# DLRM tower in raw Bass: finer-grained start of the first table lookup, weight splits interleaved with bank copies, and a reordered last tile

A Trainium2 kernel in raw Bass, reviewed for correctness before it was run.

## The reference

~~~python
import numpy as np
import jax
import jax.numpy as jnp
def _softmax(x, axis=-1):
    return jax.nn.softmax(x, axis=axis)
def _gelu(x):
    return jax.nn.gelu(x, approximate=True)
def _silu(x):
    return jax.nn.silu(x)
def _sigmoid(x):
    return jax.nn.sigmoid(x)
def _layernorm(x, axis=-1, eps=1e-05):
    m = jnp.mean(x, axis=axis, keepdims=True)
    v = jnp.var(x, axis=axis, keepdims=True)
    return (x - m) / jnp.sqrt(v + eps)
def _scatter_add(tgt, idx, src, axis=0):
    return tgt.at[idx].add(src)
def _segment_sum(src, seg, n):
    return jax.ops.segment_sum(src, seg, n)
kernel_name = 'mk_dlrm_tower_d1_rec_r8_d074cc'
def setup_inputs(seed: int=0):
    np.random.seed(seed)
    _w = jnp.asarray
    def _rec_inputs():
        import jax
        import jax.numpy as jnp
        _tk = jax.random.key(seed)
        ids = jnp.stack([jax.random.randint(jax.random.fold_in(_tk, 200 + f), (512,), 0, v, jnp.int32) for f, v in enumerate([125000, 12500, 1250, 1000, 1000, 1000, 12500, 1000, 1000, 1250, 1000, 12500, 1250, 1250, 12500, 12500, 1250, 1250, 12500, 12500, 1000, 1250, 12500, 1250, 1000, 1000])], axis=1)
        tbl_0 = 0.05 * jax.random.normal(jax.random.fold_in(_tk, 500 + 0), (125000, 128), jnp.float32)
        tbl_1 = 0.05 * jax.random.normal(jax.random.fold_in(_tk, 500 + 1), (12500, 128), jnp.float32)
        tbl_2 = 0.05 * jax.random.normal(jax.random.fold_in(_tk, 500 + 2), (1250, 128), jnp.float32)
        tbl_3 = 0.05 * jax.random.normal(jax.random.fold_in(_tk, 500 + 3), (1000, 128), jnp.float32)
        tbl_4 = 0.05 * jax.random.normal(jax.random.fold_in(_tk, 500 + 4), (1000, 128), jnp.float32)
        tbl_5 = 0.05 * jax.random.normal(jax.random.fold_in(_tk, 500 + 5), (1000, 128), jnp.float32)
        tbl_6 = 0.05 * jax.random.normal(jax.random.fold_in(_tk, 500 + 6), (12500, 128), jnp.float32)
        tbl_7 = 0.05 * jax.random.normal(jax.random.fold_in(_tk, 500 + 7), (1000, 128), jnp.float32)
        tbl_8 = 0.05 * jax.random.normal(jax.random.fold_in(_tk, 500 + 8), (1000, 128), jnp.float32)
        tbl_9 = 0.05 * jax.random.normal(jax.random.fold_in(_tk, 500 + 9), (1250, 128), jnp.float32)
        tbl_10 = 0.05 * jax.random.normal(jax.random.fold_in(_tk, 500 + 10), (1000, 128), jnp.float32)
        tbl_11 = 0.05 * jax.random.normal(jax.random.fold_in(_tk, 500 + 11), (12500, 128), jnp.float32)
        tbl_12 = 0.05 * jax.random.normal(jax.random.fold_in(_tk, 500 + 12), (1250, 128), jnp.float32)
        tbl_13 = 0.05 * jax.random.normal(jax.random.fold_in(_tk, 500 + 13), (1250, 128), jnp.float32)
        tbl_14 = 0.05 * jax.random.normal(jax.random.fold_in(_tk, 500 + 14), (12500, 128), jnp.float32)
        tbl_15 = 0.05 * jax.random.normal(jax.random.fold_in(_tk, 500 + 15), (12500, 128), jnp.float32)
        tbl_16 = 0.05 * jax.random.normal(jax.random.fold_in(_tk, 500 + 16), (1250, 128), jnp.float32)
        tbl_17 = 0.05 * jax.random.normal(jax.random.fold_in(_tk, 500 + 17), (1250, 128), jnp.float32)
        tbl_18 = 0.05 * jax.random.normal(jax.random.fold_in(_tk, 500 + 18), (12500, 128), jnp.float32)
        tbl_19 = 0.05 * jax.random.normal(jax.random.fold_in(_tk, 500 + 19), (12500, 128), jnp.float32)
        tbl_20 = 0.05 * jax.random.normal(jax.random.fold_in(_tk, 500 + 20), (1000, 128), jnp.float32)
        tbl_21 = 0.05 * jax.random.normal(jax.random.fold_in(_tk, 500 + 21), (1250, 128), jnp.float32)
        tbl_22 = 0.05 * jax.random.normal(jax.random.fold_in(_tk, 500 + 22), (12500, 128), jnp.float32)
        tbl_23 = 0.05 * jax.random.normal(jax.random.fold_in(_tk, 500 + 23), (1250, 128), jnp.float32)
        tbl_24 = 0.05 * jax.random.normal(jax.random.fold_in(_tk, 500 + 24), (1000, 128), jnp.float32)
        tbl_25 = 0.05 * jax.random.normal(jax.random.fold_in(_tk, 500 + 25), (1000, 128), jnp.float32)
        _rk = jax.random.fold_in(_tk, 7)
        r_bottom_output = -0.000520686 + 1.00062 * jax.random.normal(jax.random.fold_in(_rk, 101), (512, 128), jnp.float32)
        W_top1 = 0.0456912 * jax.random.normal(jax.random.fold_in(_tk, 801), (479, 512), jnp.float32)
        W_top2 = 0.0441942 * jax.random.normal(jax.random.fold_in(_tk, 802), (512, 256), jnp.float32)
        W_top3 = 0.0625 * jax.random.normal(jax.random.fold_in(_tk, 803), (256, 1), jnp.float32)
        b_top1 = jnp.zeros((512,), jnp.float32)
        b_top2 = jnp.zeros((256,), jnp.float32)
        return (r_bottom_output, ids, tbl_0, tbl_1, tbl_2, tbl_3, tbl_4, tbl_5, tbl_6, tbl_7, tbl_8, tbl_9, tbl_10, tbl_11, tbl_12, tbl_13, tbl_14, tbl_15, tbl_16, tbl_17, tbl_18, tbl_19, tbl_20, tbl_21, tbl_22, tbl_23, tbl_24, tbl_25, W_top1, b_top1, W_top2, b_top2, W_top3)
    r_bottom_output, ids, tbl_0, tbl_1, tbl_2, tbl_3, tbl_4, tbl_5, tbl_6, tbl_7, tbl_8, tbl_9, tbl_10, tbl_11, tbl_12, tbl_13, tbl_14, tbl_15, tbl_16, tbl_17, tbl_18, tbl_19, tbl_20, tbl_21, tbl_22, tbl_23, tbl_24, tbl_25, W_top1, b_top1, W_top2, b_top2, W_top3 = _rec_inputs()
    def _L0_rec_setup():
        import jax, jax.numpy as jnp
        import numpy as np
        NUM_FEATURES = 27
        _TRIU_I, _TRIU_J = np.triu_indices(NUM_FEATURES, k=1)
        key = jax.random.key(seed)
        k1, k2 = jax.random.split(key)
        bottom_output = jax.random.normal(k1, (2048, 128), dtype=jnp.float32)
        embeddings = jax.random.normal(k2, (2048, 26, 128), dtype=jnp.float32)
        return {'bottom_output': bottom_output, 'embeddings': embeddings}
    _L0_rec_all = _L0_rec_setup()
    _L0_rec_in = {k: v for k, v in _L0_rec_all.items() if k in ()}
    del _L0_rec_all
    return {'r_bottom_output': r_bottom_output, 'ids': ids, 'tbl_0': tbl_0, 'tbl_1': tbl_1, 'tbl_2': tbl_2, 'tbl_3': tbl_3, 'tbl_4': tbl_4, 'tbl_5': tbl_5, 'tbl_6': tbl_6, 'tbl_7': tbl_7, 'tbl_8': tbl_8, 'tbl_9': tbl_9, 'tbl_10': tbl_10, 'tbl_11': tbl_11, 'tbl_12': tbl_12, 'tbl_13': tbl_13, 'tbl_14': tbl_14, 'tbl_15': tbl_15, 'tbl_16': tbl_16, 'tbl_17': tbl_17, 'tbl_18': tbl_18, 'tbl_19': tbl_19, 'tbl_20': tbl_20, 'tbl_21': tbl_21, 'tbl_22': tbl_22, 'tbl_23': tbl_23, 'tbl_24': tbl_24, 'tbl_25': tbl_25, 'W_top1': W_top1, 'b_top1': b_top1, 'W_top2': W_top2, 'b_top2': b_top2, 'W_top3': W_top3}
def reference(r_bottom_output, ids, tbl_0, tbl_1, tbl_2, tbl_3, tbl_4, tbl_5, tbl_6, tbl_7, tbl_8, tbl_9, tbl_10, tbl_11, tbl_12, tbl_13, tbl_14, tbl_15, tbl_16, tbl_17, tbl_18, tbl_19, tbl_20, tbl_21, tbl_22, tbl_23, tbl_24, tbl_25, W_top1, b_top1, W_top2, b_top2, W_top3):
    import jax
    import jax.numpy as jnp
    def _L0_rec_ref(bottom_output, embeddings):
        import jax, jax.numpy as jnp
        import numpy as np
        NUM_FEATURES = 27
        _TRIU_I, _TRIU_J = np.triu_indices(NUM_FEATURES, k=1)
        all_emb = jnp.concatenate([bottom_output[:, None, :], embeddings], axis=1)
        gram = jnp.einsum('bfd,bgd->bfg', all_emb, all_emb)
        return gram[:, _TRIU_I, _TRIU_J]
    e = jnp.stack([tbl_0[ids[:, 0]], tbl_1[ids[:, 1]], tbl_2[ids[:, 2]], tbl_3[ids[:, 3]], tbl_4[ids[:, 4]], tbl_5[ids[:, 5]], tbl_6[ids[:, 6]], tbl_7[ids[:, 7]], tbl_8[ids[:, 8]], tbl_9[ids[:, 9]], tbl_10[ids[:, 10]], tbl_11[ids[:, 11]], tbl_12[ids[:, 12]], tbl_13[ids[:, 13]], tbl_14[ids[:, 14]], tbl_15[ids[:, 15]], tbl_16[ids[:, 16]], tbl_17[ids[:, 17]], tbl_18[ids[:, 18]], tbl_19[ids[:, 19]], tbl_20[ids[:, 20]], tbl_21[ids[:, 21]], tbl_22[ids[:, 22]], tbl_23[ids[:, 23]], tbl_24[ids[:, 24]], tbl_25[ids[:, 25]]], axis=1)
    z = _L0_rec_ref(r_bottom_output, e)
    z = z.reshape(z.shape[0], -1)
    h = jnp.concatenate([z, r_bottom_output], axis=1)
    h = jnp.maximum(h @ W_top1 + b_top1, 0.0)
    h = jnp.maximum(h @ W_top2 + b_top2, 0.0)
    y = h @ W_top3
    return y
_drawn_inputs = setup_inputs
def setup_inputs(seed=0):
    import zlib
    import numpy as np
    out = dict(_drawn_inputs(seed))
    spreads = {'b_top1': (0.0, 0.1), 'b_top2': (0.0, 0.1)}
    factors = {}
    for name, (base, spread) in spreads.items():
        noise = np.random.default_rng([zlib.crc32(name.encode()), seed]).standard_normal(out[name].shape)
        drawn = base * np.exp(spread * noise) if base else spread * noise
        out[name] = jnp.asarray(drawn.astype(out[name].dtype))
    for name, factor in factors.items():
        out[name] = (out[name] * factor).astype(out[name].dtype)
    return out
~~~

## The kernel before

This version passed the check below.

~~~python
import concourse.bass as bass
from concourse import mybir
from contextlib import ExitStack
B = 512
D = 128
TABLES = 26
FEATURES = TABLES + 1
TILES = B // 128
LAST = TILES - 1
GROUPS = 32
BANK_GROUPS = GROUPS // 2
ROWS = COLS = FEATURES - 1
KTILES = 4
FIRST = FEATURES - 4 * KTILES
MOVES = [
    (range(7, 11), 0, 10, 0, 14),
    (range(3, 7), 0, 6, 0, 24),
    (range(1, 3), 0, 2, 0, 30)]
BIAS_QUADRANT, BIAS_ROW = 3, 31
H1_AFTER = 2
N1, N2 = 512, 256
K2 = N1 // 128
LOOKED_UP = [3, 4, 5, 7, 8, 10, 20, 24, 25]
LOOKED = len(LOOKED_UP)
VOCAB = 1000
VP = 125
VK = VOCAB // VP
FIRST_CHUNKS = 2
RING = 3
HOT_RING = 14
CHUNKS = KTILES + 1 + 2
CHUNK_RING = 2 * RING
SLOT_TABLE = [None] + LOOKED_UP + [f for f in range(TABLES) if f not in LOOKED_UP]
def dve_tiles(i):
    return VK - 1 - i % 2
def act_tiles_before(i):
    return i * VK - sum(dve_tiles(j) for j in range(i))
BANKS = [range(max(end - 4, LOOKED + 1), end) for end in range(FEATURES, LOOKED + 1, -4)][::-1]
def tower(nc, bottom, ids, hot_ids, tables, w1, w2, b2, w3, out):
    fp32, fp32r, i32 = mybir.dt.float32, mybir.dt.float32r, mybir.dt.int32
    ALU, ACT = mybir.AluOpType, mybir.ActivationFunctionType
    ctx = ExitStack()
    with ctx:
        def sb(name, shape, dt=fp32):
            return ctx.enter_context(nc.sbuf_tensor(name, shape, dt))
        def pb(name, shape):
            return ctx.enter_context(nc.psum_tensor(name, shape, fp32))
        def sem(name):
            return ctx.enter_context(nc.semaphore(name))
        idx = sb("idx", [128, TILES * TABLES], i32)
        hot = sb("hot", [VP, RING, B], i32)
        row0 = sb("row0", [VP, 1], i32)
        row0f = sb("row0f", [VP, 1])
        minus_k = sb("minus_k", [VP, 2])
        tab = sb("tab", [128, RING, VK, D])
        tab_hi = sb("tab_hi", [VP, 2, VK, D], fp32r)
        tab_lo = sb("tab_lo", [VP, 2, VK, D], fp32r)
        square = sb("square", [VP, B])
        onehot = sb("onehot", [VP, HOT_RING, B], fp32r)
        bot = sb("bot", [128, TILES, D])
        emb = sb("emb", [128, 2, TABLES - LOOKED, D])
        embT = sb("embT", [128, TILES, 128, FEATURES])
        bot_hi = sb("bot_hi", [128, TILES, 128], fp32r)
        bot_lo = sb("bot_lo", [128, TILES, 128], fp32r)
        prod = sb("prod", [128, KTILES, 128])
        stage = sb("stage", [FIRST - 1, FIRST - 1, 128])
        prod_hi = sb("prod_hi", [128, KTILES, 128], fp32r)
        prod_lo = sb("prod_lo", [128, KTILES, 128], fp32r)
        w_hi = sb("w_hi", [128, CHUNKS, N1], fp32r)
        w_lo = sb("w_lo", [128, CHUNKS, N1], fp32r)
        b2s = sb("b2s", [1, N2])
        w3s = sb("w3s", [128, N2])
        b2_hi = sb("b2_hi", [1, N2], fp32r)
        b2_lo = sb("b2_lo", [1, N2], fp32r)
        ones = sb("ones", [128, 128])
        ones_r = sb("ones_r", [1, 128], fp32r)
        ident = sb("ident", [128, 128])
        h1 = sb("h1", [128, N1])
        h1T_hi = sb("h1T_hi", [128, K2, 128], fp32r)
        h1T_lo = sb("h1T_lo", [128, K2, 128], fp32r)
        h2w = sb("h2w", [128, N2])
        y = sb("y", [128, TILES])
        pT = [pb(f"pT{i}", [128, 512]) for i in range(2)]
        pG = [pb(f"pG{i}", [128, 2, 512]) for i in range(2)]
        pH1 = pb("pH1", [128, N1])
        pH2 = pb("pH2", [128, N2])
        s_ids = sem("s_ids")
        s_hotids = [sem(f"s_hotids{i}") for i in range(LOOKED)]
        s_tab = [sem(f"s_tab{i}") for i in range(LOOKED)]
        s_bot = sem("s_bot")
        s_w = [sem(f"s_w{c}") for c in range(CHUNKS)]
        s_small = sem("s_small")
        s_b2 = sem("s_b2")
        s_ident0 = sem("s_ident0")
        s_ident = sem("s_ident")
        s_row0 = sem("s_row0")
        s_row0f = sem("s_row0f")
        s_rel = sem("s_rel")
        s_ones = sem("s_ones")
        s_prod1 = sem("s_prod1")
        s_row = [[sem(f"s_row{t}_{k}") for k in range(len(BANKS))] for t in range(TILES)]
        s_tabhi = sem("s_tabhi")
        s_tablo = sem("s_tablo")
        s_hotv = sem("s_hotv")
        s_sq = sem("s_sq")
        s_hota = sem("s_hota")
        s_look = sem("s_look")
        s_lookc = sem("s_lookc")
        s_bank = sem("s_bank")
        s_bankv = sem("s_bankv")
        s_banka = sem("s_banka")
        s_bothi = sem("s_bothi")
        s_botlo = sem("s_botlo")
        s_whi = sem("s_whi")
        s_wlo = sem("s_wlo")
        s_gram = sem("s_gram")
        s_gv = sem("s_gv")
        s_ga = sem("s_ga")
        s_stv = sem("s_stv")
        s_sta = sem("s_sta")
        s_moved = sem("s_moved")
        s_phi = sem("s_phi")
        s_plo = sem("s_plo")
        s_l1 = sem("s_l1")
        s_h1 = sem("s_h1")
        s_h1p = sem("s_h1p")
        s_h1hi = sem("s_h1hi")
        s_h1lo = sem("s_h1lo")
        s_l2 = sem("s_l2")
        s_y = sem("s_y")
        s_out = sem("s_out")
        block = ctx.enter_context(nc.Block())
        w1_hi, w1_lo = w_hi[:, 0:KTILES + 1, :], w_lo[:, 0:KTILES + 1, :]
        w2_hi, w2_lo = (w[:, KTILES + 1:, :].rearrange("p c (k n) -> p (c k) n", n=N2) for w in (w_hi, w_lo))
        def bank_slots(t, i):
            slots = BANKS[i]
            return embT[:, t, :, slots[0]:slots[-1] + 1].rearrange("d p f -> d f p")
        def bank(t, i):
            return pT[(t * len(BANKS) + i) % 2][:, 0:128 * len(BANKS[i])].rearrange(
                "d (f p) -> d f p", p=128)
        def hot_rows(i, k):
            return onehot[:, (i * VK + k) % HOT_RING, :]
        def wait_hot_free(engine, i, k):
            if i * VK + k >= HOT_RING:
                engine.wait_ge(s_look, i * VK + k - HOT_RING + 1)
        def chunk(c):
            table = (LOOKED + (c % CHUNK_RING) // 2) % RING
            return tab[:, table, VK // 2 * (c % 2):VK // 2 * (c % 2 + 1), :].rearrange("p k d -> p (k d)")
        def even(t, i):
            return (t * len(BANKS) + i) % 2 == 0
        def gram_blocks(t):
            return pG[t % 2][:, :, 0:BANK_GROUPS * COLS].rearrange("p b (i c) -> p b i c", c=COLS)
        def h1_turned(t, half):
            return pG[t % 2][:, half, 0:256].rearrange("p (k b) -> p k b", b=128)
        def copy_first(copy, blocks, quadrants):
            n = FIRST - 1
            for s in quadrants:
                last = copy(stage[:, :, s::4].rearrange("p k (b i) -> p b i k", b=2),
                            blocks[32 * s:32 * s + n, :, :, 0:n])
            return last
        def copy_columns(copy, blocks, quadrants):
            for s in quadrants:
                for j in range(4):
                    first = FIRST + 4 * j
                    rows = first + 3
                    last = copy(prod[32 * j:32 * j + rows, :, s::4].rearrange("p k (b i) -> p b i k", b=2),
                                blocks[32 * s:32 * s + rows, :, :, first - 1:first + 3])
            return last
        @block.sync
        def _(sp):
            def load_lookup(i):
                if i >= RING:
                    sp.wait_ge(s_look, (i - RING + 1) * VK)
                sp.dma_start(hot[:, i % RING, :], hot_ids[i:i + 1, :].broadcast_to([VP, B])).then_inc(s_hotids[i], 16)
                sp.dma_start(tab[0:VP, i % RING, :, :], tables[LOOKED_UP[i]].rearrange(
                    "(p k) d -> p k d", k=VK)).then_inc(s_tab[i], 16)
            def load_weights(c):
                if c < CHUNK_RING:
                    sp.wait_ge(s_look, (LOOKED - RING + c // 2 + 1) * VK)
                else:
                    sp.wait_ge(s_wlo, c - CHUNK_RING + 1)
                if c <= KTILES:
                    dst, src = chunk(c), w1[:, c, :]
                else:
                    dst = chunk(c).rearrange("p (k n) -> p k n", n=N2)
                    src = w2.rearrange("(k p) n -> p k n", p=128)[:, 2 * (c - KTILES - 1):2 * (c - KTILES), :]
                sp.dma_start(dst, src).then_inc(s_w[c], 16)
            sp.dma_start(idx[:, :], ids.rearrange("(p t) f -> p (t f)", t=TILES)).then_inc(s_ids, 16)
            for k in (0, VK // 2):
                sp.dma_start(tab[0:VP, 0, k:k + VK // 2, :], tables[LOOKED_UP[0]].rearrange(
                    "(p k) d -> p k d", k=VK)[:, k:k + VK // 2, :]).then_inc(s_tab[0], 16)
            sp.dma_start(bot[:, :, :], bottom.rearrange("(p t) d -> p t d", t=TILES)).then_inc(s_bot, 16)
            load_lookup(1)
            load_lookup(2)
            sp.dma_start(b2s[:, :], b2.unsqueeze(0)).then_inc(s_small, 16)
            sp.dma_start(w3s[:, :], w3.rearrange("n o -> o n").broadcast_to([128, N2])).then_inc(s_small, 16)
            for i in range(RING, LOOKED):
                load_lookup(i)
            for c in range(CHUNKS):
                load_weights(c)
            for t in range(TILES):
                sp.wait_ge(s_stv, t + 1)
                sp.wait_ge(s_sta, t + 1)
                if t > 0:
                    sp.wait_ge(s_phi, t)
                    sp.wait_ge(s_plo, t)
                for columns, f0, f1, j, row in MOVES:
                    sp.dma_start(prod[32 * j + row:32 * j + row + f1 - f0, 0:len(columns), :],
                                 stage[f0:f1, columns[0] - 1:columns[-1]:columns.step, :]).then_inc(s_moved, 16)
            sp.wait_ge(s_y, TILES)
            sp.dma_start(out.rearrange("(p t) o -> p (t o)", t=TILES), y[:, :]).then_inc(s_out, 16)
            sp.wait_ge(s_out, 16)
        @block.gpsimd
        def _(pool):
            nc.gpsimd.iota(row0[:, :], [[0, 1]], base=0, channel_multiplier=VK).then_inc(s_row0, 1)
            nc.gpsimd.memset(ident[:, :], 0.0).then_inc(s_ident0, 1)
            pool.wait_ge(s_ident0, 1)
            nc.gpsimd.affine_select(out=ident[:, :], in_=ident[:, :], compare_op=ALU.not_equal, fill=1.0,
                                    base=0, pattern=[[-1, 128]], channel_multiplier=1).then_inc(s_ident, 1)
            pool.wait_ge(s_ids, 16)
            for t in range(TILES):
                for i, slots in enumerate(BANKS):
                    if t >= 2:
                        pool.wait_ge(s_bank, 1 + (t - 2) * len(BANKS) + i + 1)
                    for g in slots:
                        f = SLOT_TABLE[g]
                        c = t * TABLES + f
                        nc.gpsimd.indirect_dma_start(
                            out=emb[:, t % 2, g - LOOKED - 1, :], out_offset=None, in_=tables[f],
                            in_offset=bass.IndirectOffsetOnAxis(ap=idx[:, c:c + 1], axis=0),
                        ).then_inc(s_row[t][i], 16)
        @block.vector
        def _(dve):
            def copy_bank(t, i):
                if even(t, i):
                    dve.wait_ge(s_bank, 1 + t * len(BANKS) + i + 1)
                    nc.vector.tensor_copy(bank_slots(t, i), bank(t, i)).then_inc(s_bankv, 1)
            def subtract(lo, whole, hi):
                return nc.vector.tensor_tensor(lo, whole, hi, ALU.subtract)
            def low_products(t):
                if t > 0:
                    dve.wait_ge(s_l1, t)
                dve.wait_ge(s_gv, t + 1)
                dve.wait_ge(s_phi, t + 1)
                subtract(prod_lo[:, :, :], prod[:, :, :], prod_hi[:, :, :]).then_inc(s_plo, 1)
            def copy_gram(t):
                dve.wait_ge(s_gram, t + 1)
                if t == 0:
                    dve.wait_ge(s_prod1, 1)
                else:
                    dve.wait_ge(s_phi, t)
                    dve.wait_ge(s_plo, t)
                    dve.wait_ge(s_moved, 16 * len(MOVES) * t)
                copy_first(nc.vector.tensor_copy, gram_blocks(t), (0, 1)).then_inc(s_stv, 1)
                copy_columns(nc.vector.tensor_copy, gram_blocks(t), (0, 1)).then_inc(s_gv, 1)
            def low_weights(c0, c1):
                for c in range(c0, c1):
                    dve.wait_ge(s_whi, c + 1)
                    subtract(w_lo[:, c, :], chunk(c), w_hi[:, c, :]).then_inc(s_wlo, 1)
            def low_h1(t):
                for half in range(2):
                    dve.wait_ge(s_h1hi, 2 * t + half + 1)
                    if t > 0:
                        dve.wait_ge(s_l2, t)
                    subtract(h1T_lo[:, 2 * half:2 * half + 2, :], h1_turned(t, half),
                             h1T_hi[:, 2 * half:2 * half + 2, :]).then_inc(s_h1lo, 1)
            def layer3(t):
                dve.wait_ge(s_l2, t + 1)
                if t > 0:
                    dve.wait_ge(s_y, t)
                nc.vector.scalar_tensor_tensor(out=h2w[:, :], in0=pH2[:, :], scalar=0.0, in1=w3s[:, :],
                                               op0=ALU.max, op1=ALU.mult, accum_out=y[:, t:t + 1]).then_inc(s_y, 1)
            for m in range(2):
                nc.vector.memset(minus_k[:, m:m + 1], -float(VK - 2 + m))
            nc.vector.memset(ones[:, :], 1.0).then_inc(s_ones, 1)
            dve.wait_ge(s_row0, 1)
            nc.vector.tensor_copy(row0f[:, :], row0[:, :]).then_inc(s_row0f, 1)
            dve.wait_ge(s_row0f, 1)
            for i in range(LOOKED):
                dve.wait_ge(s_hotids[i], 16)
                nc.vector.tensor_scalar(hot[:, i % RING, :], hot[:, i % RING, :], row0f[:, :], None,
                                        ALU.subtract).then_inc(s_rel, 1)
                dve.wait_ge(s_rel, i + 1)
                for k in range(dve_tiles(i)):
                    wait_hot_free(dve, i, k)
                    nc.vector.tensor_scalar(hot_rows(i, k), hot[:, i % RING, :], float(k), None,
                                            ALU.is_equal).then_inc(s_hotv, 1)
                dve.wait_ge(s_tabhi, i + 1)
                if i >= 2:
                    dve.wait_ge(s_look, (i - 1) * VK)
                subtract(tab_lo[:, i % 2, :, :], tab[0:VP, i % RING, :, :], tab_hi[:, i % 2, :, :]).then_inc(s_tablo, 1)
                if 2 <= i < 2 + len(BANKS):
                    copy_bank(0, i - 2)
            low_weights(0, FIRST_CHUNKS)
            for i in range(LOOKED - 2, len(BANKS)):
                copy_bank(0, i)
            dve.wait_ge(s_bothi, 1)
            subtract(bot_lo[:, :, :], embT[:, :, :, 0], bot_hi[:, :, :]).then_inc(s_botlo, 1)
            dve.wait_ge(s_small, 32)
            nc.vector.tensor_copy(ones_r[:, :], ones[0:1, :]).then_inc(s_b2, 1)
            nc.vector.tensor_copy(b2_hi[:, :], b2s[:, :]).then_inc(s_b2, 1)
            dve.wait_ge(s_b2, 2)
            subtract(b2_lo[:, :], b2s[:, :], b2_hi[:, :]).then_inc(s_b2, 1)
            low_weights(FIRST_CHUNKS, KTILES + 1)
            for i in range(0, len(BANKS)):
                copy_bank(1, i)
            for t in range(TILES):
                copy_gram(t)
                if t > 0:
                    for i in range(len(BANKS)):
                        if i == H1_AFTER:
                            low_h1(t - 1)
                        if t < LAST:
                            copy_bank(t + 1, i)
                low_products(t)
                if t > 0:
                    layer3(t - 1)
                else:
                    low_weights(KTILES + 1, CHUNKS)
            low_h1(LAST)
            layer3(LAST)
        @block.scalar
        def _(act):
            def copy_bank(t, i):
                if not even(t, i):
                    act.wait_ge(s_bank, 1 + t * len(BANKS) + i + 1)
                    nc.scalar.copy(bank_slots(t, i), bank(t, i)).then_inc(s_banka, 1)
            def start_lookup(i):
                if i == 0:
                    act.wait_ge(s_tab[0], 32)
                else:
                    act.wait_ge(s_tab[i], 16)
                if i >= 2:
                    act.wait_ge(s_look, (i - 1) * VK)
                nc.scalar.copy(tab_hi[:, i % 2, :, :], tab[0:VP, i % RING, :, :]).then_inc(s_tabhi, 1)
                act.wait_ge(s_rel, i + 1)
                for k in range(dve_tiles(i), VK):
                    n = act_tiles_before(i) + k - dve_tiles(i)
                    if n > 0:
                        act.wait_ge(s_hota, n)
                    nc.scalar.activation(square[:, :], hot[:, i % RING, :], ACT.Square,
                                         bias=minus_k[:, k - VK + 2:k - VK + 3]).then_inc(s_sq, 1)
                    act.wait_ge(s_sq, n + 1)
                    wait_hot_free(act, i, k)
                    nc.scalar.activation(hot_rows(i, k), square[:, :], ACT.Relu,
                                         bias=ones[0:VP, 0:1], scale=-1.0).then_inc(s_hota, 1)
            def high_weights(c0, c1):
                for c in range(c0, c1):
                    act.wait_ge(s_w[c], 16)
                    nc.scalar.copy(w_hi[:, c, :], chunk(c)).then_inc(s_whi, 1)
            def high_products(t):
                if t > 0:
                    act.wait_ge(s_l1, t)
                act.wait_ge(s_gv, t + 1)
                act.wait_ge(s_ga, t + 1)
                act.wait_ge(s_moved, 16 * len(MOVES) * (t + 1))
                nc.scalar.copy(prod_hi[:, :, :], prod[:, :, :]).then_inc(s_phi, 1)
            def copy_gram(t):
                act.wait_ge(s_gram, t + 1)
                if t == 0:
                    act.wait_ge(s_prod1, 1)
                else:
                    act.wait_ge(s_phi, t)
                    act.wait_ge(s_plo, t)
                    act.wait_ge(s_moved, 16 * len(MOVES) * t)
                copy_first(nc.scalar.copy, gram_blocks(t), (2, 3)).then_inc(s_sta, 1)
                copy_columns(nc.scalar.copy, gram_blocks(t), (2, 3)).then_inc(s_ga, 1)
            def relu(t):
                act.wait_ge(s_l1, t + 1)
                for half in range(2):
                    if t > 0:
                        act.wait_ge(s_h1p, 2 * (t - 1) + half + 1)
                    cols = slice(N1 // 2 * half, N1 // 2 * (half + 1))
                    nc.scalar.activation(h1[:, cols], pH1[:, cols], ACT.Relu).then_inc(s_h1, 1)
            def high_h1(t):
                for half in range(2):
                    act.wait_ge(s_h1p, 2 * t + half + 1)
                    if t > 0:
                        act.wait_ge(s_l2, t)
                    nc.scalar.copy(h1T_hi[:, 2 * half:2 * half + 2, :], h1_turned(t, half)).then_inc(s_h1hi, 1)
            act.dma_start(hot[:, 0, :], hot_ids[0:1, :].broadcast_to([VP, B])).then_inc(s_hotids[0], 16)
            act.wait_ge(s_ones, 1)
            nc.scalar.copy(prod[:, :, :], ones[:, :].unsqueeze(1).broadcast_to([128, KTILES, 128])).then_inc(s_prod1, 1)
            start_lookup(0)
            for i in range(LOOKED):
                if i + 1 < LOOKED:
                    start_lookup(i + 1)
                else:
                    high_weights(0, FIRST_CHUNKS)
                if i == 0:
                    act.wait_ge(s_bank, 1)
                    nc.scalar.copy(embT[:, :, :, 0], pT[1][:, :].rearrange("d (t p) -> d t p", p=128)).then_inc(s_banka, 1)
                act.wait_ge(s_look, (i + 1) * VK)
                nc.scalar.copy(embT[:, :, :, 1 + i], pG[i % 2][:, 0, :].rearrange(
                    "d (t p) -> d t p", p=128)).then_inc(s_lookc, 1)
                if 0 < i <= len(BANKS):
                    copy_bank(0, i - 1)
            act.wait_ge(s_banka, 1)
            nc.scalar.copy(bot_hi[:, :, :], embT[:, :, :, 0]).then_inc(s_bothi, 1)
            high_weights(FIRST_CHUNKS, KTILES + 1)
            for i in range(0, len(BANKS)):
                copy_bank(1, i)
            for t in range(TILES):
                copy_gram(t)
                if t > 0:
                    relu(t - 1)
                    for i in range(len(BANKS)):
                        if i == H1_AFTER:
                            high_h1(t - 1)
                        if t < LAST:
                            copy_bank(t + 1, i)
                high_products(t)
                if t == 0:
                    high_weights(KTILES + 1, CHUNKS)
            relu(LAST)
            high_h1(LAST)
        @block.tensor
        def _(pe):
            def transpose_bank(t, i):
                slots = BANKS[i]
                pe.wait_ge(s_row[t][i], 16 * len(slots))
                n = (t * len(BANKS) + i) // 2
                if not even(t, i):
                    pe.wait_ge(s_banka, 1 + n)
                elif n > 0:
                    pe.wait_ge(s_bankv, n)
                for m, g in enumerate(slots):
                    last = nc.tensor.transpose(bank(t, i)[:, m, :], emb[:, t % 2, g - LOOKED - 1, :], ident[:, :])
                last.then_inc(s_bank, 1)
            def banks_copied(t, n):
                total = t * len(BANKS) + n
                pe.wait_ge(s_bankv, (total + 1) // 2)
                pe.wait_ge(s_banka, 1 + total // 2)
            def gram(t, groups):
                for i in groups:
                    for s in range(4):
                        p = 4 * i + s
                        last = nc.tensor.matmul(
                            gram_blocks(t)[32 * s:32 * s + ROWS, i // BANK_GROUPS, i % BANK_GROUPS, :],
                            embT[:, t, p, 0:ROWS], embT[:, t, p, 1:FEATURES], start=True, stop=True)
                    if i == GROUPS - 1:
                        last.then_inc(s_gram, 1)
            def terms(psum, a_hi, a_lo, b_hi, b_lo, start, stop, hi_ready, lo_ready):
                K = a_lo.shape[1]
                for k in range(K):
                    hi_ready(k)
                    nc.tensor.matmul(psum, a_hi[:, k, :], b_hi[:, k, :], start=start and k == 0, stop=False)
                    nc.tensor.matmul(psum, a_hi[:, k, :], b_lo[:, k, :], start=False, stop=False)
                for k in range(K):
                    lo_ready(k)
                    last = nc.tensor.matmul(psum, a_lo[:, k, :], b_hi[:, k, :], start=False, stop=stop and k == K - 1)
                return last
            def layer1(t):
                if t == 0:
                    pe.wait_ge(s_wlo, KTILES + 1)
                else:
                    pe.wait_ge(s_h1, 2 * t)
                terms(pH1[:, :], bot_hi[:, t:t + 1, :], bot_lo[:, t:t + 1, :], w1_hi[:, KTILES:, :],
                      w1_lo[:, KTILES:, :], True, False,
                      lambda k: pe.wait_ge(s_bothi, 1), lambda k: pe.wait_ge(s_botlo, 1))
                terms(pH1[:, :], prod_hi, prod_lo, w1_hi, w1_lo, False, True,
                      lambda k: pe.wait_ge(s_phi, t + 1), lambda k: pe.wait_ge(s_plo, t + 1)).then_inc(s_l1, 1)
            def transpose_h1(t):
                for n in range(K2):
                    if n % 2 == 0:
                        pe.wait_ge(s_h1, 2 * t + n // 2 + 1)
                    last = nc.tensor.transpose(h1_turned(t, n // 2)[:, n % 2, :], h1[:, 128 * n:128 * (n + 1)], ident[:, :])
                    if n % 2:
                        last.then_inc(s_h1p, 1)
            def layer2(t):
                if t == 0:
                    pe.wait_ge(s_wlo, CHUNKS)
                    pe.wait_ge(s_b2, 3)
                else:
                    pe.wait_ge(s_y, t)
                nc.tensor.matmul(pH2[:, :], ones_r[:, :], b2_hi[:, :], start=True, stop=False)
                nc.tensor.matmul(pH2[:, :], ones_r[:, :], b2_lo[:, :], start=False, stop=False)
                terms(pH2[:, :], h1T_hi, h1T_lo, w2_hi, w2_lo, False, True,
                      lambda k: pe.wait_ge(s_h1hi, 2 * t + 1 + k // 2),
                      lambda k: pe.wait_ge(s_h1lo, 2 * t + 1 + k // 2)).then_inc(s_l2, 1)
            for i in range(LOOKED):
                if i >= 2:
                    pe.wait_ge(s_lookc, i - 1)
                pe.wait_ge(s_tabhi, i + 1)
                for k in range(VK):
                    if k < dve_tiles(i):
                        pe.wait_ge(s_hotv, i * VK - act_tiles_before(i) + k + 1)
                    else:
                        pe.wait_ge(s_hota, act_tiles_before(i) + k - dve_tiles(i) + 1)
                    nc.tensor.matmul(pG[i % 2][:, 0, :], tab_hi[:, i % 2, k, :], hot_rows(i, k),
                                     start=(k == 0), stop=False)
                pe.wait_ge(s_tablo, i + 1)
                for k in range(VK):
                    nc.tensor.matmul(pG[i % 2][:, 0, :], tab_lo[:, i % 2, k, :], hot_rows(i, k),
                                     start=False, stop=(k == VK - 1)).then_inc(s_look, 1)
                if i == 0:
                    pe.wait_ge(s_ident, 1)
                    pe.wait_ge(s_bot, 16)
                    for t in range(TILES):
                        last = nc.tensor.transpose(pT[1][:, 128 * t:128 * (t + 1)], bot[:, t, :], ident[:, :])
                    last.then_inc(s_bank, 1)
                elif i <= len(BANKS):
                    transpose_bank(0, i - 1)
            pe.wait_ge(s_lookc, LOOKED)
            for t in range(TILES):
                banks_copied(t, len(BANKS))
                if t == 0:
                    share = GROUPS // (len(BANKS) + 1)
                    for i in range(len(BANKS)):
                        gram(0, range(share * i, share * (i + 1)))
                        transpose_bank(1, i)
                    gram(0, range(share * len(BANKS), GROUPS))
                else:
                    gram(t, range(GROUPS))
                    layer1(t - 1)
                    for i in range(len(BANKS)):
                        if i == H1_AFTER:
                            transpose_h1(t - 1)
                        if t < LAST:
                            transpose_bank(t + 1, i)
                    layer2(t - 1)
            layer1(LAST)
            transpose_h1(LAST)
            layer2(LAST)
def weight_rows():
    import numpy as np
    zero = FEATURES * (FEATURES - 1) // 2 + D + 1
    feature = [0] + [f + 1 for f in SLOT_TABLE[1:]]
    rows = np.full((4, 32, KTILES + 1), zero)
    place = {(f, g): ((g - FIRST) // 4, f, (g - FIRST) % 4) for g in range(FIRST, FEATURES) for f in range(g)}
    for columns, f0, f1, j, row in MOVES:
        place.update({(f, g): (j, row + f - f0, k) for k, g in enumerate(columns) for f in range(f0, min(f1, g))})
    for (f, g), at in place.items():
        a, b = sorted((feature[f], feature[g]))
        rows[at] = a * (2 * FEATURES - a - 1) // 2 + b - a - 1
    rows[BIAS_QUADRANT, BIAS_ROW, 0] = zero - 1
    rows = rows.reshape(128, KTILES + 1)
    rows[:, KTILES] = zero - 1 - D + np.arange(D)
    return rows
def kernel(**inputs):
    import numpy as np
    import concourse.bacc as bacc
    from concourse import mybir
    from concourse.bass_utils import run_bass_kernel_spmd as run
    nc = bacc.Bacc("TRN2", target_bir_lowering=False, num_devices=1)
    w1 = np.asarray(inputs["W_top1"])
    b1 = np.asarray(inputs["b_top1"])
    ids = np.asarray(inputs["ids"])
    arrays = {"bottom": inputs["r_bottom_output"], "ids": ids}
    arrays["hot_ids"] = ids.reshape(128, TILES, TABLES).transpose(2, 1, 0)[LOOKED_UP].reshape(LOOKED, B)
    arrays.update({f"tbl_{f}": inputs[f"tbl_{f}"] for f in range(TABLES)})
    arrays["w1"] = np.concatenate([w1, b1[None], np.zeros_like(b1[None])])[weight_rows()]
    arrays.update({"w2": inputs["W_top2"], "b2": inputs["b_top2"], "w3": inputs["W_top3"]})
    arrays = {name: np.ascontiguousarray(a) for name, a in arrays.items()}
    aps = {name: nc.dram_tensor(name, a.shape, mybir.dt.from_np(a.dtype), kind="ExternalInput").ap()
           for name, a in arrays.items()}
    out = nc.dram_tensor("out", (B, 1), mybir.dt.float32, kind="ExternalOutput").ap()
    tower(nc, aps["bottom"], aps["ids"], aps["hot_ids"], [aps[f"tbl_{f}"] for f in range(TABLES)],
          aps["w1"], aps["w2"], aps["b2"], aps["w3"], out)
    r = run(nc, [arrays], core_ids=[0])
    return r.results[0]["out"]
~~~

## The change

The change shortens the kernel's head and tail. Table 0, already loaded by two DMAs, is rounded into `tab_hi` one half at a time, so TensorE can begin the first one-hot matmuls before the second half is converted. Two transposes of tile 1 move ahead of the wait on the lookup copies, and the layer 1 weight splits are interleaved with the bank copies. The last tile is peeled out of the loop, so that layer 1 of tile 2 and the last bank transpose run ahead of the last Gram product.

~~~diff
--- before.py
+++ after.py
@@ -30,8 +30,10 @@
 HOT_RING = 14
 CHUNKS = KTILES + 1 + 2
 CHUNK_RING = 2 * RING
 SLOT_TABLE = [None] + LOOKED_UP + [f for f in range(TABLES) if f not in LOOKED_UP]
+def banks_ahead(t):
+    return len(BANKS) - (t + 1 == LAST)
 def dve_tiles(i):
     return VK - 1 - i % 2
 def act_tiles_before(i):
     return i * VK - sum(dve_tiles(j) for j in range(i))
@@ -284,9 +286,9 @@
                 for k in range(dve_tiles(i)):
                     wait_hot_free(dve, i, k)
                     nc.vector.tensor_scalar(hot_rows(i, k), hot[:, i % RING, :], float(k), None,
                                             ALU.is_equal).then_inc(s_hotv, 1)
-                dve.wait_ge(s_tabhi, i + 1)
+                dve.wait_ge(s_tabhi, i + 2)
                 if i >= 2:
                     dve.wait_ge(s_look, (i - 1) * VK)
                 subtract(tab_lo[:, i % 2, :, :], tab[0:VP, i % RING, :, :], tab_hi[:, i % 2, :, :]).then_inc(s_tablo, 1)
                 if 2 <= i < 2 + len(BANKS):
@@ -300,24 +302,29 @@
             nc.vector.tensor_copy(ones_r[:, :], ones[0:1, :]).then_inc(s_b2, 1)
             nc.vector.tensor_copy(b2_hi[:, :], b2s[:, :]).then_inc(s_b2, 1)
             dve.wait_ge(s_b2, 2)
             subtract(b2_lo[:, :], b2s[:, :], b2_hi[:, :]).then_inc(s_b2, 1)
-            low_weights(FIRST_CHUNKS, KTILES + 1)
-            for i in range(0, len(BANKS)):
+            for i in range(len(BANKS)):
                 copy_bank(1, i)
-            for t in range(TILES):
+                if FIRST_CHUNKS + i <= KTILES:
+                    low_weights(FIRST_CHUNKS + i, FIRST_CHUNKS + i + 1)
+            for t in range(LAST):
                 copy_gram(t)
                 if t > 0:
-                    for i in range(len(BANKS)):
+                    for i in range(banks_ahead(t)):
                         if i == H1_AFTER:
                             low_h1(t - 1)
-                        if t < LAST:
-                            copy_bank(t + 1, i)
+                        copy_bank(t + 1, i)
                 low_products(t)
                 if t > 0:
                     layer3(t - 1)
                 else:
                     low_weights(KTILES + 1, CHUNKS)
+            copy_bank(LAST, len(BANKS) - 1)
+            low_h1(LAST - 1)
+            copy_gram(LAST)
+            layer3(LAST - 1)
+            low_products(LAST)
             low_h1(LAST)
             layer3(LAST)
         @block.scalar
         def _(act):
@@ -325,15 +332,14 @@
                 if not even(t, i):
                     act.wait_ge(s_bank, 1 + t * len(BANKS) + i + 1)
                     nc.scalar.copy(bank_slots(t, i), bank(t, i)).then_inc(s_banka, 1)
             def start_lookup(i):
-                if i == 0:
-                    act.wait_ge(s_tab[0], 32)
-                else:
-                    act.wait_ge(s_tab[i], 16)
                 if i >= 2:
                     act.wait_ge(s_look, (i - 1) * VK)
-                nc.scalar.copy(tab_hi[:, i % 2, :, :], tab[0:VP, i % RING, :, :]).then_inc(s_tabhi, 1)
+                step = VK // 2 if i == 0 else VK
+                for k in range(0, VK, step):
+                    act.wait_ge(s_tab[i], 16 * (k // step + 1))
+                    nc.scalar.copy(tab_hi[:, i % 2, k:k + step, :], tab[0:VP, i % RING, k:k + step, :]).then_inc(s_tabhi, 1)
                 act.wait_ge(s_rel, i + 1)
                 for k in range(dve_tiles(i), VK):
                     n = act_tiles_before(i) + k - dve_tiles(i)
                     if n > 0:
@@ -396,23 +402,28 @@
                 if 0 < i <= len(BANKS):
                     copy_bank(0, i - 1)
             act.wait_ge(s_banka, 1)
             nc.scalar.copy(bot_hi[:, :, :], embT[:, :, :, 0]).then_inc(s_bothi, 1)
-            high_weights(FIRST_CHUNKS, KTILES + 1)
-            for i in range(0, len(BANKS)):
+            for i in range(len(BANKS)):
                 copy_bank(1, i)
-            for t in range(TILES):
+                if FIRST_CHUNKS + i <= KTILES:
+                    high_weights(FIRST_CHUNKS + i, FIRST_CHUNKS + i + 1)
+            for t in range(LAST):
                 copy_gram(t)
                 if t > 0:
                     relu(t - 1)
-                    for i in range(len(BANKS)):
+                    for i in range(banks_ahead(t)):
                         if i == H1_AFTER:
                             high_h1(t - 1)
-                        if t < LAST:
-                            copy_bank(t + 1, i)
+                        copy_bank(t + 1, i)
                 high_products(t)
                 if t == 0:
                     high_weights(KTILES + 1, CHUNKS)
+            copy_bank(LAST, len(BANKS) - 1)
+            relu(LAST - 1)
+            high_h1(LAST - 1)
+            copy_gram(LAST)
+            high_products(LAST)
             relu(LAST)
             high_h1(LAST)
         @block.tensor
         def _(pe):
@@ -480,10 +491,10 @@
                       lambda k: pe.wait_ge(s_h1lo, 2 * t + 1 + k // 2)).then_inc(s_l2, 1)
             for i in range(LOOKED):
                 if i >= 2:
                     pe.wait_ge(s_lookc, i - 1)
-                pe.wait_ge(s_tabhi, i + 1)
                 for k in range(VK):
+                    pe.wait_ge(s_tabhi, i + 1 if i == 0 and k < VK // 2 else i + 2)
                     if k < dve_tiles(i):
                         pe.wait_ge(s_hotv, i * VK - act_tiles_before(i) + k + 1)
                     else:
                         pe.wait_ge(s_hota, act_tiles_before(i) + k - dve_tiles(i) + 1)
@@ -500,26 +511,33 @@
                         last = nc.tensor.transpose(pT[1][:, 128 * t:128 * (t + 1)], bot[:, t, :], ident[:, :])
                     last.then_inc(s_bank, 1)
                 elif i <= len(BANKS):
                     transpose_bank(0, i - 1)
+            transpose_bank(1, 0)
+            transpose_bank(1, 1)
             pe.wait_ge(s_lookc, LOOKED)
-            for t in range(TILES):
+            for t in range(LAST):
                 banks_copied(t, len(BANKS))
                 if t == 0:
-                    share = GROUPS // (len(BANKS) + 1)
-                    for i in range(len(BANKS)):
-                        gram(0, range(share * i, share * (i + 1)))
+                    share = GROUPS // (len(BANKS) - 1)
+                    for i in range(2, len(BANKS)):
+                        gram(0, range(share * (i - 2), share * (i - 1)))
                         transpose_bank(1, i)
-                    gram(0, range(share * len(BANKS), GROUPS))
+                    gram(0, range(share * (len(BANKS) - 2), GROUPS))
                 else:
                     gram(t, range(GROUPS))
                     layer1(t - 1)
-                    for i in range(len(BANKS)):
+                    for i in range(banks_ahead(t)):
                         if i == H1_AFTER:
                             transpose_h1(t - 1)
-                        if t < LAST:
-                            transpose_bank(t + 1, i)
+                        transpose_bank(t + 1, i)
                     layer2(t - 1)
+            layer1(LAST - 1)
+            transpose_bank(LAST, len(BANKS) - 1)
+            transpose_h1(LAST - 1)
+            banks_copied(LAST, len(BANKS))
+            gram(LAST, range(GROUPS))
+            layer2(LAST - 1)
             layer1(LAST)
             transpose_h1(LAST)
             layer2(LAST)
 def weight_rows():
~~~

## The check

The check is the build for the chip, then a run in the instruction-level simulator with its race detector on. The run must end, and the outputs must be finite and agree with the reference within bounds. The ways it can end:

A. it passes
B. a data race: two accesses to the same memory (SBUF, PSUM or DRAM) that nothing orders, a PSUM bank conflict among them
C. a semaphore race: a wait that different increments can meet, or an increment or clear that is not ordered with a wait and can change what the wait sees
D. deadlock or hang: instructions wait on each other for ever, whether the build finds the cycle, the simulator stops, or the run times out
E. NaN or inf turns up in an output or on the way
F. wrong values: finite, but they differ from the reference by more than the check allows
G. a read of memory that was never written or still holds another tile's data, or an access out of bounds
H. the build refuses the kernel: no space, an operand or instruction that the hardware rules do not allow, or a check of the builder such as low-precision accumulation
I. the chip stops the program with an error

## The review, before the run

`BANKS` has five entries of 1, 4, 4, 4 and 4 slots, and bank index n = 5t + i alternates between `pT[0]` (copied by VectorE) and `pT[1]` (copied by ScalarE).

**`s_tabhi` counts.** Table 0 now gives two increments and each later table one, so table i is complete at i + 2 and the total is 10. VectorE waits `i + 2`. TensorE waits 1 for k < 4 of table 0 and `i + 2` otherwise. All increments come from ScalarE in order. Safe.

**Early transposes.** `transpose_bank(1, 0)` is index 5 and waits `s_banka` ≥ 3: the bottom copy plus indices 1 and 3. `transpose_bank(1, 1)` is index 6 and waits `s_bankv` ≥ 3: indices 0, 2 and 4. Those copies all happen inside the lookup loop, so nothing blocks. `emb` half 1 is guarded by `s_row[1][i]`.

**Gram of tile 0.** `share` is 8. The ranges are 0–8, 8–16, 16–24 and 24–32, so every group is covered and `s_gram` fires once. `pG[0]` is free after `s_lookc` ≥ 9.

**Weights.** Chunks 2, 3 and 4 keep their order on both engines. Chunk 6 still waits `s_wlo` ≥ 1, which low_weights(0, 2) has already supplied. No cycle.

**Bank order in the tail.** `banks_ahead(2)` is 4, so indices 15–18 run in the loop and 19 after it. `s_bank` still rises in index order, which the Pool waits rely on. Index 19 waits `s_banka` ≥ 10, reached after index 17. `copy_bank(LAST, 4)` does nothing on VectorE and copies on ScalarE.

**PSUM in the tail.** `transpose_h1(2)` overwrites `pG[0]` after layer1(2), whose `s_phi` ≥ 3 implies `s_gv` and `s_ga` ≥ 3. `gram(3)` overwrites `pG[1]` after layer2(1), which waited `s_h1hi` and `s_h1lo` ≥ 4. High and low h1 of tile 2 read `pG[0]` while `gram(3)` writes `pG[1]`. `pH1` is guarded by `s_h1` ≥ 4 and 6, `pH2` by `s_y` ≥ 2 and 3.

**Deadlock in the tail.** layer1(2) needs phi and plo of tile 2, both issued before ScalarE and VectorE leave the loop. layer2(2) needs `s_y` ≥ 2, given by layer3(1). VectorE runs copy_gram(3) before layer3(2), so `s_gv` reaches 4. Every wait has an earlier producer.

**`prod` and `stage`.** copy_gram(3) waits `s_phi` 3, `s_plo` 3 and `s_moved` 144. The three moves per tile are always awaited at cumulative totals. Numerics are unchanged.

**Least trusted: `s_tab[0]`.** SP issues two DMAs back to back, one per half of table 0, both with `.then_inc(s_tab[0], 16)`. The old code waited for 32, the total of both. The new loop does `act.wait_ge(s_tab[i], 16 * (k // step + 1))` with i = 0, so its first wait is for 16 while both DMAs may be in flight.

Sixteen is not tied to the first half. The Trainium skill's DMA page says that increments of a transfer come from engines finishing independently, and that two transfers in flight sharing a semaphore can fill each other's count. Being issued on the same queue does not order their completion.

The numbers are bad here. The outer dimension is 125 partitions, whose largest divisor up to 16 is 5. By that page's HWDGE rule each DMA has 11 of its 16 increments posted at once by the issuing sequencer. Two such DMAs give 22, so the wait for 16 can pass before any byte lands. ScalarE would then read `tab[0:VP, 0, 0:4, :]` too early.

No other wait in the kernel stops part-way through concurrent DMAs on one semaphore. `s_small` waits 32, `s_row` waits `16 * len(slots)`, and lookups and chunks have their own semaphores. The only doubt is whether the detector treats one SP queue as completing in order, in which case this would pass. It could also report the read of `tab` as a data race.

Chances: A 16%, B 7%, C 71%, D 2%, E 1%, F 1%, G 1%, H 1%, I 0%.

Forecast: C

## The result

The version failed with a semaphore race.

~~~text
SemaphoreRace: Activation (I-660) waits for semaphore $110 s_tab0 >= 16, which can be met by SP (I-53) (incremented it to 16) and also by SP (I-54) (incremented it to 32): on hardware the wait may pass after either.
~~~

## The repair

A later version passed the same check. Against the failing version:

~~~diff
--- before.py
+++ after.py
@@ -89,6 +89,7 @@
         s_ids = sem("s_ids")
         s_hotids = [sem(f"s_hotids{i}") for i in range(LOOKED)]
         s_tab = [sem(f"s_tab{i}") for i in range(LOOKED)]
+        s_tab0_rest = sem("s_tab0_rest")
         s_bot = sem("s_bot")
         s_w = [sem(f"s_w{c}") for c in range(CHUNKS)]
         s_small = sem("s_small")
@@ -190,7 +191,7 @@
             sp.dma_start(idx[:, :], ids.rearrange("(p t) f -> p (t f)", t=TILES)).then_inc(s_ids, 16)
             for k in (0, VK // 2):
                 sp.dma_start(tab[0:VP, 0, k:k + VK // 2, :], tables[LOOKED_UP[0]].rearrange(
-                    "(p k) d -> p k d", k=VK)[:, k:k + VK // 2, :]).then_inc(s_tab[0], 16)
+                    "(p k) d -> p k d", k=VK)[:, k:k + VK // 2, :]).then_inc(s_tab0_rest if k > 0 else s_tab[0], 16)
             sp.dma_start(bot[:, :, :], bottom.rearrange("(p t) d -> p t d", t=TILES)).then_inc(s_bot, 16)
             load_lookup(1)
             load_lookup(2)
@@ -337,7 +338,7 @@
                     act.wait_ge(s_look, (i - 1) * VK)
                 step = VK // 2 if i == 0 else VK
                 for k in range(0, VK, step):
-                    act.wait_ge(s_tab[i], 16 * (k // step + 1))
+                    act.wait_ge(s_tab0_rest if k > 0 else s_tab[i], 16)
                     nc.scalar.copy(tab_hi[:, i % 2, k:k + step, :], tab[0:VP, i % RING, k:k + step, :]).then_inc(s_tabhi, 1)
                 act.wait_ge(s_rel, i + 1)
                 for k in range(dve_tiles(i), VK):
~~~

## Which parts matter

Each of these was run through the same check:

- only the part of the repair at lines 92 to 92 (from `s_bot = sem("s_bot")`) of the failing version: failed with a semaphore race, as before
- the repair without its part at lines 193 to 193 (from `"(p k) d -> p k d", k=VK)[:, k:k + VK // 2, :]).then_inc(s_tab[0], 16)`) of the failing version: failed with a semaphore race, as before
- the repair without its part at lines 340 to 340 (from `act.wait_ge(s_tab[i], 16 * (k // step + 1))`) of the failing version: deadlocked ("DeadlockException: Deadlock detected! / simulate(): machine quiescent with 19 timeline(s) still parked — deadlock: /   core 0 I-236: parked on SemWait { wait: SyncWait { sync_type: semaphore, id: 164, ant_name: Some("s_bank"), wait_mode: sem_ge_imm, wait_value: Some(2), wait_reg: None }, receive_overhead_ns: 8 }")

## Why

**The fault.** SP loads table 0 with two DMAs from `for k in (0, VK // 2):`. Both end in `.then_inc(s_tab[0], 16)`, and neither waits for the other. `load_lookup` is called only for tables 1 and up, so these two are the only increments of `s_tab[0]`, which is `s_tab0` in the message.

The version before waited once, `act.wait_ge(s_tab[0], 32)`. Thirty-two is the total of both DMAs, so it can be met only when both have completed.

The change replaced it with `act.wait_ge(s_tab[i], 16 * (k // step + 1))`. For `i == 0`, `step` is 8 // 2 = 4 and the loop runs k = 0 and k = 4. The waits are 16 * (0 + 1) = 16 and 16 * (1 + 1) = 32.

The second wait is still the full total. The first is meant to say that `tab[0:VP, 0, 0:4, :]` has landed, but 16 says only that sixteen increments have come from somewhere. SP's first three DMAs in code order are `idx`, the k = 0 half and the k = 4 half. I-53 and I-54 are therefore the two halves, being the only increments of that semaphore. I-660 is the k = 0 wait in `start_lookup(0)`, the only wait for 16 on it.

The message states this: the wait "can be met by SP (I-53) (incremented it to 16) and also by SP (I-54) (incremented it to 32)".

**The repair.** It has three parts:

- A new semaphore, `s_tab0_rest = sem("s_tab0_rest")`.
- The second half's DMA increments it: `.then_inc(s_tab0_rest if k > 0 else s_tab[0], 16)`.
- ScalarE waits for each half on its own semaphore: `act.wait_ge(s_tab0_rest if k > 0 else s_tab[i], 16)`.

Each semaphore now has one DMA behind it, and 16 is that DMA's full count. This is a cure, because the ambiguity itself is gone. The split copy and the early TensorE start are kept.

**What the partial runs decide.**

- The declaration alone leaves the same semaphore race.
- Without the producer part, both DMAs still increment `s_tab[0]`, and the first wait for 16 races as before.
- Without the consumer part, the run deadlocks. `s_tab[0]` now ends at 16. In code order, ScalarE passes its k = 0 wait, makes its first `s_tabhi` increment, and then waits for 32 on a semaphore that nothing will raise again.

In that deadlock TensorE gets through k < 4 of table 0 and then needs `s_tabhi` ≥ 2. It never reaches the transposes that increment `s_bank`. The printed instruction, parked on `s_bank` ≥ 2, is downstream of that. Its value fits the Pool's wait at t = 2, i = 0. VectorE's wait for the same value comes after its own `dve.wait_ge(s_tabhi, i + 2)`, where it would already be held.

**Unrelated lines.** The `s_tabhi` counts, the early transposes, the interleaved weight splits and the peeled last tile are untouched by the repair, and the repaired version passed.

**Not settled.** No run shows whether a data race on `tab` would also have been reported, or what values a chip would produce.

## On a chip

Yes: the Trainium skill's DMA page says that two DMAs in flight on one semaphore can fill each other's count, and by its rule a 125-partition HWDGE transfer uses 5 engines and posts 11 of 16 increments at once, so two such transfers could reach 22 before any data lands. ScalarE could then round stale bytes into the first half of `tab_hi`. By the code, `tab_lo` is formed later from the landed table minus that same `tab_hi`, so finite stale bytes of about the table's size might cost precision rather than give gross errors, while very large values could swamp the sum and NaN bytes would spread; no chip run is shown.

## The review in hindsight

The review was right about the letter and the line. The deciding step was to ask what the number 16 proves: "Sixteen is not tied to the first half." It compared the old wait for 32, the total of both DMAs, with the new wait for 16 while two DMAs carrying `.then_inc(s_tab[0], 16)` were outstanding. It then separated this place from the rest by checking that other DMA waits stop at a full total or have their own semaphore.

Its arithmetic of 11 + 11 = 22 goes beyond the tool message, which speaks only of whole increments to 16 and 32. It supports harm on hardware and was not needed for the forecast.

Its one stated doubt, that same-queue DMAs might be treated as completing in order, was answered by the run: the detector does not assume such an order. No step in its tracing of the reordered tail is contradicted by the runs, since the repaired version keeps that tail and passes.

## What to carry to other kernels

When one wait for a total is split into waits for parts, list every increment of that semaphore that can be in flight at the first, smaller wait. If two DMAs can both contribute, the partial count names neither of them; give each its own semaphore, since a shared issuing queue does not order their completion. Change the producer and the consumer together: here either one alone left the race or turned it into a deadlock.
